# Cross-attention pipeline: start-up waits on token, row-placement and output-copy semaphores, with an initial credit for the output-copy count

A Trainium2 kernel in raw Bass, reviewed for correctness before it was run.

## The reference

~~~python
import numpy as np
import jax
import jax.numpy as jnp
def _softmax(x, axis=-1):
    return jax.nn.softmax(x, axis=axis)
def _gelu(x):
    return jax.nn.gelu(x, approximate=True)
def _silu(x):
    return jax.nn.silu(x)
def _sigmoid(x):
    return jax.nn.sigmoid(x)
def _layernorm(x, axis=-1, eps=1e-05):
    m = jnp.mean(x, axis=axis, keepdims=True)
    v = jnp.var(x, axis=axis, keepdims=True)
    return (x - m) / jnp.sqrt(v + eps)
def _scatter_add(tgt, idx, src, axis=0):
    return tgt.at[idx].add(src)
def _segment_sum(src, seg, n):
    return jax.ops.segment_sum(src, seg, n)
kernel_name = 'mk_decoder_preln_d1_seqx_r4_8d13db'
def setup_inputs(seed: int=0):
    np.random.seed(seed)
    _w = jnp.asarray
    def _rec_inputs():
        import jax
        import jax.numpy as jnp
        _rk = jax.random.key(seed)
        x = -0.0002928 + 1 * jax.random.normal(jax.random.fold_in(_rk, 1), (1, 2048, 256), jnp.float32)
        _lenS = 2048 - jax.random.randint(jax.random.fold_in(_rk, 7), (1,), 0, max(1, 2048 // 4) + 1, jnp.int32)
        _lenS2 = 1601 - jax.random.randint(jax.random.fold_in(_rk, 8), (1,), 0, max(1, 1601 // 4) + 1, jnp.int32)
        _ctx_1024P = jax.random.normal(jax.random.fold_in(_rk, 11), (1, 16, 256), jnp.float32)
        _ctx_1024c = jax.random.dirichlet(jax.random.fold_in(_rk, 511), 0.3 * jnp.ones((16,), jnp.float32), (1, 1601))
        _ctx_1024t = jnp.einsum('bsk,bkd->bsd', _ctx_1024c, _ctx_1024P)
        _ctx_1024t = _ctx_1024t * jax.lax.rsqrt(jnp.mean(jnp.square(_ctx_1024t)) + 1e-12) * 0.953939
        ctx_1024 = -1.39393e-06 + 0.999914 * (_ctx_1024t + 0.3 * jax.random.normal(jax.random.fold_in(_rk, 611), (1, 1601, 256), jnp.float32))
        _validS = jnp.arange(2048)[None, :] < _lenS[:, None]
        _validS2 = jnp.arange(1601)[None, :] < _lenS2[:, None]
        _causal = jnp.tril(jnp.ones((2048, 2048), dtype=bool))
        mask_BxS2_ik0 = jnp.where(jnp.broadcast_to(_validS2[:, :], (1, 1601)), 0, 1).astype(jnp.int32)
        return (x, ctx_1024, mask_BxS2_ik0)
    x, ctx_1024, mask_BxS2_ik0 = _rec_inputs()
    def _L0_attn_setup():
        import jax, jax.numpy as jnp
        import numpy as np
        def _rope_tables(T, d):
            half = d // 2
            i = jnp.arange(half, dtype=jnp.float32)
            theta = 10000.0 ** (-2.0 * i / d)
            m = jnp.arange(T, dtype=jnp.float32)[:, None]
            ang = m * theta[None, :]
            return (jnp.cos(ang), jnp.sin(ang))
        def _rotate(v, cos, sin):
            B, T, d = v.shape
            half = d // 2
            v2 = v.reshape(B, T, half, 2)
            even, odd = (v2[..., 0], v2[..., 1])
            c = cos[None, :, :]
            s = sin[None, :, :]
            new_even = even * c - odd * s
            new_odd = even * s + odd * c
            return jnp.stack([new_even, new_odd], axis=-1).reshape(B, T, d)
        key = jax.random.key(seed)
        k1, k2, k3, k4 = jax.random.split(key, 4)
        B, T, d = (4, 512, 256)
        x = jax.random.normal(k1, (B, T, d), dtype=jnp.float32)
        scale = 0.02
        Wq = jax.random.normal(k2, (d, d), dtype=jnp.float32) * scale
        Wk = jax.random.normal(k3, (d, d), dtype=jnp.float32) * scale
        Wv = jax.random.normal(k4, (d, d), dtype=jnp.float32) * scale
        return {'x': x, 'Wq': Wq, 'Wk': Wk, 'Wv': Wv}
    _L0_attn_all = _L0_attn_setup()
    _L0_attn_in = {k: v for k, v in _L0_attn_all.items() if k in ('Wq', 'Wk', 'Wv')}
    del _L0_attn_all
    def _L0_xattn_setup():
        import jax, jax.numpy as jnp
        import numpy as np
        B, SQ, SKV, D, H = (2, 512, 512, 256, 16)
        W = D // H
        def _heads(x):
            b, s, _ = x.shape
            return x.reshape(b, s, H, W).transpose(0, 2, 1, 3)
        key = jax.random.key(seed)
        ks = jax.random.split(key, 10)
        s = 1.0 / np.sqrt(D)
        return {'x_q': jax.random.normal(ks[0], (B, SQ, D), jnp.float32), 'x_k': jax.random.normal(ks[1], (B, SKV, D), jnp.float32), 'x_v': jax.random.normal(ks[2], (B, SKV, D), jnp.float32), 'mask': jax.random.randint(ks[3], (B, SKV), 0, 2, jnp.int32), 'Wq': jax.random.normal(ks[4], (D, D), jnp.float32) * s, 'bq': jnp.zeros((D,), jnp.float32), 'Wk': jax.random.normal(ks[5], (D, D), jnp.float32) * s, 'bk': jnp.zeros((D,), jnp.float32), 'Wv': jax.random.normal(ks[6], (D, D), jnp.float32) * s, 'bv': jnp.zeros((D,), jnp.float32)}
    _L0_xattn_all = _L0_xattn_setup()
    _L0_xattn_in = {k: v for k, v in _L0_xattn_all.items() if k in ('Wq', 'bq', 'Wk', 'bk', 'Wv', 'bv')}
    del _L0_xattn_all
    def _L0_ffn_setup():
        import jax, jax.numpy as jnp
        import numpy as np
        B, S, D_MODEL, D_HIDDEN = (4, 512, 256, 1024)
        def act_quant(x):
            scale = 127.0 / jnp.clip(jnp.max(jnp.abs(x), axis=-1, keepdims=True), 1e-05)
            return jnp.clip(jnp.round(x * scale), -128, 127) / scale
        def weight_quant(w):
            scale = 1.0 / jnp.clip(jnp.mean(jnp.abs(w)), 1e-05)
            return jnp.clip(jnp.round(w * scale), -1, 1) / scale
        def bit_linear(x, w):
            xq = x + jax.lax.stop_gradient(act_quant(x) - x)
            wq = w + jax.lax.stop_gradient(weight_quant(w) - w)
            return jnp.einsum('bsd,hd->bsh', xq, wq)
        def depthwise_conv1d(x_bcl, w, b):
            y = jax.lax.conv_general_dilated(x_bcl, w, window_strides=(1,), padding=[(1, 1)], dimension_numbers=('NCH', 'OIH', 'NCH'), feature_group_count=x_bcl.shape[1])
            return y + b[None, :, None]
        key = jax.random.key(seed)
        ks = jax.random.split(key, 5)
        lim1 = 1.0 / np.sqrt(D_MODEL)
        lim2 = 1.0 / np.sqrt(D_HIDDEN)
        limc = 1.0 / np.sqrt(3.0)
        return {'x': jax.random.normal(ks[0], (B, S, D_MODEL), dtype=jnp.float32), 'w1': jax.random.uniform(ks[1], (D_HIDDEN, D_MODEL), jnp.float32, -lim1, lim1), 'conv_w': jax.random.uniform(ks[2], (D_HIDDEN, 1, 3), jnp.float32, -limc, limc), 'conv_b': jax.random.uniform(ks[3], (D_HIDDEN,), jnp.float32, -limc, limc), 'w2': jax.random.uniform(ks[4], (D_MODEL, D_HIDDEN), jnp.float32, -lim2, lim2)}
    _L0_ffn_all = _L0_ffn_setup()
    _L0_ffn_in = {k: v for k, v in _L0_ffn_all.items() if k in ('w1', 'conv_w', 'conv_b', 'w2')}
    del _L0_ffn_all
    return {'x': x, 'ctx_1024': ctx_1024, 'mask_BxS2_ik0': mask_BxS2_ik0, 'L0_attn_Wq': _L0_attn_in['Wq'], 'L0_attn_Wk': _L0_attn_in['Wk'], 'L0_attn_Wv': _L0_attn_in['Wv'], 'L0_xattn_Wq': _L0_xattn_in['Wq'], 'L0_xattn_bq': _L0_xattn_in['bq'], 'L0_xattn_Wk': _L0_xattn_in['Wk'], 'L0_xattn_bk': _L0_xattn_in['bk'], 'L0_xattn_Wv': _L0_xattn_in['Wv'], 'L0_xattn_bv': _L0_xattn_in['bv'], 'L0_ffn_w1': _L0_ffn_in['w1'], 'L0_ffn_conv_w': _L0_ffn_in['conv_w'], 'L0_ffn_conv_b': _L0_ffn_in['conv_b'], 'L0_ffn_w2': _L0_ffn_in['w2']}
def reference(x, ctx_1024, mask_BxS2_ik0, L0_attn_Wq, L0_attn_Wk, L0_attn_Wv, L0_xattn_Wq, L0_xattn_bq, L0_xattn_Wk, L0_xattn_bk, L0_xattn_Wv, L0_xattn_bv, L0_ffn_w1, L0_ffn_conv_w, L0_ffn_conv_b, L0_ffn_w2):
    import jax
    import jax.numpy as jnp
    def _L0_attn_ref(x, Wq, Wk, Wv):
        import jax, jax.numpy as jnp
        import numpy as np
        def _rope_tables(T, d):
            half = d // 2
            i = jnp.arange(half, dtype=jnp.float32)
            theta = 10000.0 ** (-2.0 * i / d)
            m = jnp.arange(T, dtype=jnp.float32)[:, None]
            ang = m * theta[None, :]
            return (jnp.cos(ang), jnp.sin(ang))
        def _rotate(v, cos, sin):
            B, T, d = v.shape
            half = d // 2
            v2 = v.reshape(B, T, half, 2)
            even, odd = (v2[..., 0], v2[..., 1])
            c = cos[None, :, :]
            s = sin[None, :, :]
            new_even = even * c - odd * s
            new_odd = even * s + odd * c
            return jnp.stack([new_even, new_odd], axis=-1).reshape(B, T, d)
        B, T, d = x.shape
        cos, sin = _rope_tables(T, d)
        Q = jnp.einsum('btd,ed->bte', x, Wq)
        K = jnp.einsum('btd,ed->bte', x, Wk)
        V = jnp.einsum('btd,ed->bte', x, Wv)
        Qr = _rotate(Q, cos, sin)
        Kr = _rotate(K, cos, sin)
        scores = jnp.einsum('bqd,bkd->bqk', Qr, Kr) / jnp.sqrt(jnp.float32(d))
        mask = jnp.tril(jnp.ones((T, T), dtype=bool), k=1)
        scores = jnp.where(mask[None, :, :], scores, -jnp.inf)
        attn = jax.nn.softmax(scores, axis=-1)
        out = jnp.einsum('bqk,bkd->bqd', attn, V)
        return out
    def _L0_xattn_ref(x_q, x_k, x_v, mask, Wq, bq, Wk, bk, Wv, bv):
        import jax, jax.numpy as jnp
        import numpy as np
        B, SQ, SKV, D, H = (2, 512, 512, 256, 16)
        W = D // H
        def _heads(x):
            b, s, _ = x.shape
            return x.reshape(b, s, H, W).transpose(0, 2, 1, 3)
        q = _heads(x_q @ Wq.T + bq)
        k = _heads(x_k @ Wk.T + bk)
        v = _heads(x_v @ Wv.T + bv)
        scores = jnp.einsum('bhqw,bhkw->bhqk', q, k) / np.sqrt(W).astype(np.float32)
        m = mask[:, None, None, :].astype(scores.dtype)
        scores = scores - 10000.0 * (1.0 - m)
        p = jax.nn.softmax(scores, axis=-1)
        h = jnp.einsum('bhqk,bhkw->bhqw', p, v)
        return h.transpose(0, 2, 1, 3).reshape(x_q.shape[0], x_q.shape[1], D)
    def _L0_ffn_ref(x, w1, conv_w, conv_b, w2):
        import jax, jax.numpy as jnp
        import numpy as np
        B, S, D_MODEL, D_HIDDEN = (4, 512, 256, 1024)
        def act_quant(x):
            scale = 127.0 / jnp.clip(jnp.max(jnp.abs(x), axis=-1, keepdims=True), 1e-05)
            return jnp.clip(jnp.round(x * scale), -128, 127) / scale
        def weight_quant(w):
            scale = 1.0 / jnp.clip(jnp.mean(jnp.abs(w)), 1e-05)
            return jnp.clip(jnp.round(w * scale), -1, 1) / scale
        def bit_linear(x, w):
            xq = x + jax.lax.stop_gradient(act_quant(x) - x)
            wq = w + jax.lax.stop_gradient(weight_quant(w) - w)
            return jnp.einsum('bsd,hd->bsh', xq, wq)
        def depthwise_conv1d(x_bcl, w, b):
            y = jax.lax.conv_general_dilated(x_bcl, w, window_strides=(1,), padding=[(1, 1)], dimension_numbers=('NCH', 'OIH', 'NCH'), feature_group_count=x_bcl.shape[1])
            return y + b[None, :, None]
        h = bit_linear(x, w1)
        h = depthwise_conv1d(h.transpose(0, 2, 1), conv_w, conv_b)
        h = h.transpose(0, 2, 1)
        h = jax.nn.silu(h)
        return bit_linear(h, w2)
    x = x + _L0_attn_ref(_layernorm(x, axis=-1), L0_attn_Wq, L0_attn_Wk, L0_attn_Wv)
    x = x + _L0_xattn_ref(_layernorm(x, axis=-1), ctx_1024, ctx_1024, mask_BxS2_ik0, L0_xattn_Wq, L0_xattn_bq, L0_xattn_Wk, L0_xattn_bk, L0_xattn_Wv, L0_xattn_bv)
    x = x + _L0_ffn_ref(_layernorm(x, axis=-1), L0_ffn_w1, L0_ffn_conv_w, L0_ffn_conv_b, L0_ffn_w2)
    return x
_drawn_inputs = setup_inputs
def setup_inputs(seed=0):
    import zlib
    import numpy as np
    out = dict(_drawn_inputs(seed))
    spreads = {'L0_xattn_bq': (0.0, 0.449), 'L0_xattn_bk': (0.0, 0.8), 'L0_xattn_bv': (0.0, 0.1)}
    factors = {'L0_attn_Wq': 8.0, 'L0_attn_Wk': 8.0, 'L0_attn_Wv': 3.261}
    for name, (base, spread) in spreads.items():
        noise = np.random.default_rng([zlib.crc32(name.encode()), seed]).standard_normal(out[name].shape)
        drawn = base * np.exp(spread * noise) if base else spread * noise
        out[name] = jnp.asarray(drawn.astype(out[name].dtype))
    for name, factor in factors.items():
        out[name] = (out[name] * factor).astype(out[name].dtype)
    return out
~~~

## The kernel before

This version passed the check below.

Parts that the change does not touch are left out, as marked.

~~~python
from contextlib import ExitStack
import numpy as np
import concourse.bass as bass
from concourse import mybir
P = 128
T = 2048
D = 256
TILES = T // P
CH = D // P
S2 = 1601
KT = (S2 + P - 1) // P
LAST = S2 - (KT - 1) * P
H = 16
W = D // H
F = 1024
FT = F // P
BANK = 512
QB = T // BANK
HG = 4
GROUPS = H // HG
EPS = 1e-5
QMAX = 127.0
TINY = 1e-5
ROUND = 12582912.0
MASKED = -3.0e38
PARTS = 6
MASK_ROW = PARTS * W
C_ROW = MASK_ROW + 3
ROWS = C_ROW + 2
FW = 104
# ... lines 31 to 33 left out
ALU = mybir.AluOpType
ACT = mybir.ActivationFunctionType
AX = mybir.AxisListType
# ... lines 37 to 49 left out
def build(nc, x, ctx_in, mask, wa, wx, bx, w1, w2, cw, cb, cos, sin, out):
    with ExitStack() as whole:
        def sb(stack, name, shape, dt=F32):
            return stack.enter_context(nc.sbuf_tensor(name, shape, dt))
        def ps(stack, name, shape, dt=F32):
            return stack.enter_context(nc.psum_tensor(name, shape, dt))
        def sem(name):
            return whole.enter_context(nc.semaphore(name))
# ... lines 58 to 77 left out
        PER = TILES // QB
# ... lines 79 to 107 left out
        with ExitStack() as attn:
# ... lines 109 to 253 left out
            with ExitStack() as st:
# ... lines 255 to 273 left out
                SCALE = float(D) ** -0.5
# ... lines 275 to 381 left out
        with ExitStack() as cross:
# ... lines 383 to 385 left out
            with ExitStack() as st:
# ... lines 387 to 397 left out
                NFK = 5
# ... lines 399 to 430 left out
                NCG = len(ctx_groups) * CH
# ... lines 432 to 536 left out
                        for t in range(PER):
                            tt = tb * PER + t
                            nc.vector.tensor_scalar(normed[:, t, :], x_sb[:, tt, :], meanvar[:, tt, 0:1], rstd[:, tt:tt + 1],
                                                    ALU.subtract, ALU.mult).then_inc(normed2, 1)
                        for j in range(2):
                            n = 2 * tb + j
                            if n == 0:
                                v_steps.need(v_steps.n)
                                dve.wait_ge(bq_ready, 1)
                            dve.wait_ge(q_full, n + 1)
                            for t in range(2):
                                nc.vector.scalar_tensor_tensor(q_all[:, 2 * n + t, :], q_ps[n % 2][:, t * D:(t + 1) * D], W ** -0.5, bq_scaled[:],
                                                               ALU.mult, ALU.add).then_inc(q_ready, 1)
                @block.tensor
                def _(pe):
                    pe.wait_ge(ctx_loaded, 32)
                    for n in range(NCG):
                        a, b = ctx_groups[n // CH]
                        if n >= 2:
                            pe.wait_ge(tp_copied, n - 1)
                        for j in range(a, b):
                            k = keys_in(j)
                            last = nc.tensor.transpose(tp[n % 2][:, (j - a) * P:(j - a) * P + k], ctx_sb[0:k, j, n % CH * P:(n % CH + 1) * P],
                                                       ident[0:k, 0:k])
                        last.then_inc(tp_full, 1)
                    pe.wait_ge(tp_copied, NCG)
                    pe.wait_ge(wx_loaded, 32)
                    def feats(kt):
                        b = kt % NFK
                        pe.wait_ge(tok_ready, 3 * (kt + 1))
                        pe.wait_ge(mask_done, NFK + kt + 1)
                        for half in range(2):
                            n = 2 * kt + half
                            if n >= 2:
                                pe.wait_ge(kf_copied, n - 1)
                            for h in range(H // 2):
                                last = nc.tensor.transpose(kf_ps[n % 2][0:ROWS, h, :], key_tok[b][:, half * H // 2 + h, 0:ROWS], ident_b[:])
                            last.then_inc(kf_full, 1)
                    for kt in range(KT):
                        k = keys_in(kt)
                        if kt >= 2:
                            pe.wait_ge(kv_read, 2 * (kt - 1))
                        for c in range(CH):
                            last = nc.tensor.matmul(kv_ps[kt % 2][0:k, :], ctxT[:, c, kt * P:kt * P + k],
                                                    wx_sb[:, c, 1:3, :].rearrange("p a d -> p (a d)"), start=c == 0, stop=c == CH - 1)
                        last.then_inc(kv_full, 1)
                        if kt >= 3:
                            feats(kt - 3)
                    for kt in range(KT - 3, KT):
                        feats(kt)
                    for tb in range(QB):
                        pe.wait_ge(normed2, PER * (tb + 1))
                        for c in range(CH):
                            n = NCG + tb * CH + c
                            pe.wait_ge(tp_copied, n - 1)
                            transpose_group(pe, normed, tp[n % 2], c, 0).then_inc(tp_full, 1)
                        pe.wait_ge(tp_copied, NCG + CH * (tb + 1))
                        for j in range(2):
                            n = 2 * tb + j
                            if n >= 2:
                                pe.wait_ge(q_ready, 2 * (n - 1))
                            for t in range(2):
                                for c in range(CH):
                                    last = nc.tensor.matmul(q_ps[n % 2][:, t * D:(t + 1) * D], normedT[:, c, (2 * j + t) * P:(2 * j + t + 1) * P],
                                                            wx_sb[:, c, 0, :], start=c == 0, stop=c == CH - 1)
                            last.then_inc(q_full, 1)
            cross_attention(nc, x_sb, key_feats, values_sb, q_all, ident, ident_b, sb, ps, sem, v_steps, p_steps)
        feed_forward(nc, x_sb, out, ident, ident_b, w1q, w2q, wmean, cw_sb, cb_sb, meanvar, rstd, std, sb, ps, sem, v_steps,
                     norm_stats, norm_root)
STEPS = KT
UNITS = 2 * STEPS * GROUPS
CHUNKS = 4
NMAX = BANK // P * HG * CHUNKS
def chunk(c):
    edges = [0] + [S2 - (S2 // CHUNKS) * (CHUNKS - 1 - i) for i in range(CHUNKS)]
    return slice(edges[c], edges[c + 1])
def max_share(k):
    n = STEPS - 3
    return range(NMAX * k // n, NMAX * (k + 1) // n) if k < n else range(0)
def misc_events(block_is_last):
    order = []
    for g in range(GROUPS):
        if g:
            order.append(("out", g - 1))
        two = not block_is_last or g + 2 < GROUPS
        if two:
            order.append(("feats", g, 0))
        if not block_is_last or g + 1 < GROUPS:
            order.append(("max", g))
        if two:
            order.append(("feats", g, 1))
    order.append(("out", GROUPS - 1))
    return {e: n for n, e in enumerate(order)}
def cross_attention(nc, x_sb, key_feats, values_sb, q_all, ident, ident_b, sb, ps, sem, v_steps, p_steps):
    QT = BANK // P
    with ExitStack() as st:
        q_feats = [sb(st, f"q_feats{g}", [P, HG, BANK], BF16) for g in range(GROUPS)]
        q_tok = sb(st, "q_tok", [P, QT, HG, FW], BF16)
        q_rest = sb(st, "q_rest", [P, QT, HG * W])
        q_rest2 = sb(st, "q_rest2", [P, QT, HG * W])
        probs = [sb(st, f"xprobs{i}", [P, 2, BANK]) for i in range(4)]
        part_max = sb(st, "part_max", [P, QT * HG, CHUNKS])
        neg_max = sb(st, "xneg_max", [P, QT, HG])
        neg_rest = sb(st, "neg_rest", [P, QT, HG])
        max_tok = sb(st, "max_tok", [P, QT, 2, HG], BF16)
        max_rows = sb(st, "max_rows", [2 * HG, BANK], BF16)
        outT = sb(st, "outT", [P, BANK])
        total_inv = sb(st, "xtotal_inv", [P, QT, HG])
        normal = sb(st, "normal", [P, QT, HG, W])
        s_ps = [ps(st, f"xs_ps{i}", [P, 2, BANK]) for i in range(2)]
        m_ps = [ps(st, f"m_ps{i}", [P, BANK]) for i in range(2)]
        o_ps = ps(st, "xo_ps", [P, BANK])
        misc = ps(st, "misc", [P, BANK])
        misc_b = misc[:].bitcast(BF16)
        tok_ready = sem("q_tok_ready")
        tok_used = sem("q_tok_used")
        q_feats_ready = sem("q_feats_ready")
        scores_ready = sem("scores_ready")
        exps_done = sem("exps_done")
        values_done = sem("values_done")
        out_copied = sem("out_copied")
        max_mm = sem("max_mm")
        max_read = sem("max_read")
        max_tok_ready = sem("max_tok_ready")
        max_rows_ready = sem("max_rows_ready")
        max_placed = sem("max_placed")
        misc_full = sem("misc_full")
        misc_free = sem("misc_free")
        total_ready = sem("total_ready")
        normal_ready = sem("normal_ready")
        x2_ready = sem("x2_ready")
        neg_ready = sem("neg_ready")
        parts_ready = sem("parts_ready")
        pool_held = sem("pool_held")
        block = st.enter_context(nc.Block())
        CREDIT = 2
        PRO = 5
        normal_events = misc_events(False)
        last_events = misc_events(True)
        NEV = len(normal_events)
        class At:
            def __init__(self, qb):
                last = isinstance(qb, int)
                self.qb, self.last = qb, last
                self.it = qb * GROUPS
                self.unit = qb * UNITS
                self.step = qb * (STEPS * GROUPS)
                self.mx = qb * (NMAX * GROUPS) + NMAX
                self.ev = qb * NEV + PRO
                self.events = last_events if last else normal_events
            def misc(self, *e):
                return self.ev + self.events[e]
        def run_blocks(engine, body):
            with engine.Fori(0, QB - 1) as qb:
                body(At(qb))
            body(At(QB - 1))
        def tokens_of(qb, d, g):
            n = g + d
            return (qb + n // GROUPS) * QT, n % GROUPS
        @block.gpsimd
        def _(pool):
            p_steps.then(nc.gpsimd.memset(q_tok[:], 1.0))
            def hold(on, value):
                pool.wait_ge(on, value)
                pool.sem_inc(pool_held, 1)
            def split(t0, g, count):
                heads = slice(g * HG * W, (g + 1) * HG * W)
                src = q_all[:, bass.ds(t0, QT), heads]
                def parts(n, m=1):
                    return q_tok[:, :, :, n * W:(n + m) * W].rearrange("p t h w -> p (t h) w")
                hold(tok_used, count)
                nc.gpsimd.tensor_copy(q_tok[:, :, :, 0:W], src.rearrange("p t (h w) -> p t h w", h=HG)).then_inc(parts_ready, 1)
                hold(parts_ready, count * 4 + 1)
                nc.gpsimd.tensor_tensor(q_rest[:].rearrange("p t (h w) -> p t h w", h=HG), src.rearrange("p t (h w) -> p t h w", h=HG),
                                        q_tok[:, :, :, 0:W], ALU.subtract).then_inc(parts_ready, 1)
                nc.gpsimd.tensor_copy(parts(1), parts(0)).then_inc(tok_ready, 1)
                nc.gpsimd.tensor_copy(parts(2), parts(0)).then_inc(tok_ready, 1)
                hold(parts_ready, count * 4 + 2)
                nc.gpsimd.tensor_copy(q_tok[:, :, :, 3 * W:4 * W], q_rest[:].rearrange("p t (h w) -> p t h w", h=HG)).then_inc(parts_ready, 1)
                hold(parts_ready, count * 4 + 3)
                nc.gpsimd.tensor_tensor(q_rest2[:].rearrange("p t (h w) -> p t h w", h=HG), q_rest[:].rearrange("p t (h w) -> p t h w", h=HG),
                                        q_tok[:, :, :, 3 * W:4 * W], ALU.subtract).then_inc(parts_ready, 1)
                nc.gpsimd.tensor_copy(parts(4), parts(3)).then_inc(tok_ready, 1)
                hold(parts_ready, count * 4 + 4)
                nc.gpsimd.tensor_copy(q_tok[:, :, :, 5 * W:6 * W], q_rest2[:].rearrange("p t (h w) -> p t h w", h=HG)).then_inc(tok_ready, 1)
            split(0, 0, 0)
            split(0, 1, 1)
            def body(at):
                for g in range(GROUPS):
                    if not at.last or g + 2 < GROUPS:
                        t0, gg = tokens_of(at.qb, 2, g)
                        split(t0, gg, at.it + g + 2)
            run_blocks(pool, body)
        @block.sync
        def _(sp):
            def place(g, count):
                sp.wait_ge(max_rows_ready, count + 1)
                for j in range(2):
                    sp.dma_start(q_feats[g][C_ROW + j:C_ROW + j + 1, :, :], max_rows[j * HG:(j + 1) * HG, :]).then_inc(max_placed, 16)
            place(0, 0)
            def body(at):
                for g in range(GROUPS):
                    if not at.last or g + 1 < GROUPS:
                        place((g + 1) % GROUPS, at.it + g + 1)
            run_blocks(sp, body)
        @block.scalar
        def _(act):
            act.sem_inc(exps_done, CREDIT)
            act.sem_inc(misc_free, 1)
            def feats(g, r, event):
                act.wait_ge(misc_full, event + 1)
                nc.scalar.activation(q_feats[g][0:C_ROW, 2 * r:2 * r + 2, :], misc_b[0:C_ROW, :].rearrange("p (h n) -> p h n", h=2),
                                     ACT.Copy).then_inc(misc_free, 1)
            def rows(count, event):
                act.wait_ge(misc_full, event + 1)
                act.wait_ge(max_placed, count * 32)
                nc.scalar.activation(max_rows[:], misc_b[0:2 * HG, 0:BANK], ACT.Copy).then_inc(misc_free, 1)
                act.wait_ge(misc_free, event + 2)
                act.sem_inc(max_rows_ready, 1)
            feats(0, 0, 0)
            feats(0, 1, 1)
            rows(0, 2)
            feats(1, 0, 3)
            feats(1, 1, 4)
            def body(at):
                for g in range(GROUPS):
                    for k in range(STEPS):
                        n = g * STEPS + k
                        keys = keys_in(k)
                        for j in range(2):
                            u = 2 * n + j
                            act.wait_ge(scores_ready, at.unit + u + 1)
                            act.wait_ge(values_done, at.step + n + 1)
                            nc.scalar.activation(probs[u % 4][0:keys, :, :], s_ps[u % 2][0:keys, :, :], ACT.Exp).then_inc(exps_done, 1)
                        if g and k == 0:
                            copy_out(at, g - 1)
                        if not at.last or g + 2 < GROUPS:
                            if k == STEPS - 3:
                                feats((g + 2) % GROUPS, 0, at.misc("feats", g, 0))
                            if k == STEPS - 1:
                                feats((g + 2) % GROUPS, 1, at.misc("feats", g, 1))
                        if k == STEPS - 2 and (not at.last or g + 1 < GROUPS):
                            rows(at.it + g + 1, at.misc("max", g))
                copy_out(at, GROUPS - 1)
            def copy_out(at, g):
                act.wait_ge(values_done, at.step + (g + 1) * STEPS + CREDIT)
                nc.scalar.activation(outT[:], o_ps[:], ACT.Copy).then_inc(out_copied, 1)
            run_blocks(act, body)
        @block.vector
        def _(dve):
            dve.sem_inc(max_read, CREDIT)
            def maxes(js, base):
                for j in js:
                    c = chunk(j % CHUNKS)
                    h, t = j // (CHUNKS * QT), j // CHUNKS % QT
                    dve.wait_ge(max_mm, base + j + 1)
                    nc.vector.tensor_reduce(part_max[:, t * HG + h, j % CHUNKS:j % CHUNKS + 1], m_ps[j % 2][:, 0:c.stop - c.start], AX.X,
                                            ALU.max).then_inc(max_read, 1)
            def finish_max(base, count):
                dve.wait_ge(max_read, base + NMAX + CREDIT)
                nc.vector.tensor_reduce(neg_max[:], part_max[:].rearrange("p (t h) c -> p t h c", t=QT), AX.X, ALU.max, negate=True).then_inc(neg_ready, 1)
                dve.wait_ge(neg_ready, count * 3 + 1)
                nc.vector.tensor_copy(max_tok[:, :, 0, :], neg_max[:]).then_inc(neg_ready, 1)
                dve.wait_ge(neg_ready, count * 3 + 2)
                nc.vector.tensor_tensor(neg_rest[:], neg_max[:], max_tok[:, :, 0, :], ALU.subtract).then_inc(neg_ready, 1)
                dve.wait_ge(neg_ready, count * 3 + 3)
                nc.vector.tensor_copy(max_tok[:, :, 1, :], neg_rest[:]).then_inc(max_tok_ready, 1)
            def residual(at, g):
                event = at.misc("out", g)
                count = at.it + g
                view = misc[:].rearrange("p (t h w) -> p t h w", t=QT, h=HG)
                dve.wait_ge(misc_full, event + 1)
                nc.vector.reciprocal(total_inv[:], view[:, :, :, W]).then_inc(total_ready, 1)
                dve.wait_ge(total_ready, count + 1)
                nc.vector.tensor_tensor(normal[:], view[:, :, :, 0:W], total_inv[:].rearrange("p t (h a) -> p t h a", a=1).to_broadcast([P, QT, HG, W]),
                                        ALU.mult).then_inc(misc_free, 1)
                dve.wait_ge(misc_free, event + 2)
                heads = x_sb[:, bass.ds(at.qb * QT, QT), g * HG * W:(g + 1) * HG * W]
                nc.vector.tensor_tensor(heads, heads, normal[:].rearrange("p t h w -> p t (h w)"), ALU.add).then_inc(x2_ready, 1)
            maxes(range(NMAX), 0)
            finish_max(0, 0)
            def body(at):
                for g in range(GROUPS):
                    ahead = not at.last or g + 1 < GROUPS
                    base = at.mx + g * NMAX
                    for k in range(STEPS):
                        if g and k == 2:
                            residual(at, g - 1)
                        if ahead:
                            maxes(max_share(k), base)
                    if ahead:
                        finish_max(base, at.it + g + 1)
                residual(at, GROUPS - 1)
            run_blocks(dve, body)
        @block.tensor
        def _(pe):
            pe.sem_inc(values_done, CREDIT)
            def feats(g, r, count, event):
                pe.wait_ge(tok_ready, 4 * (count + 1))
                pe.wait_ge(misc_free, event + 1)
                for h in range(2):
                    for t in range(QT):
                        last = nc.tensor.transpose(misc_b[0:C_ROW, (h * QT + t) * P:(h * QT + t + 1) * P], q_tok[:, t, 2 * r + h, 0:C_ROW], ident_b[:])
                last.then_inc(misc_full, 1)
                if r:
                    pe.wait_ge(misc_full, event + 1)
                    pe.sem_inc(tok_used, 1)
            def max_rows_up(count, event):
                pe.wait_ge(max_tok_ready, count + 1)
                pe.wait_ge(misc_free, event + 1)
                for t in range(QT):
                    last = nc.tensor.transpose(misc_b[0:2 * HG, t * P:(t + 1) * P], max_tok[:, t, :, :].rearrange("p j h -> p (j h)"), ident_b[:])
                last.then_inc(misc_full, 1)
            def maxes(js, g, base):
                for j in js:
                    c = chunk(j % CHUNKS)
                    h, t = j // (CHUNKS * QT), j // CHUNKS % QT
                    pe.wait_ge(max_read, base + j + 1)
                    nc.tensor.matmul(m_ps[j % 2][:, 0:c.stop - c.start], q_feats[g][0:C_ROW, h, t * P:(t + 1) * P],
                                     key_feats[0:C_ROW, g * HG + h, c], start=True, stop=True).then_inc(max_mm, 1)
            def outs(at, g):
                pe.wait_ge(out_copied, at.it + g + 1)
                pe.wait_ge(misc_free, at.misc("out", g) + 1)
                for t in range(QT):
                    last = nc.tensor.transpose(misc[:, t * P:(t + 1) * P], outT[:, t * P:(t + 1) * P], ident[:])
                last.then_inc(misc_full, 1)
            feats(0, 0, 0, 0)
            feats(0, 1, 0, 1)
            pe.wait_ge(misc_free, 3)
            maxes(range(NMAX), 0, 0)
            max_rows_up(0, 2)
            feats(1, 0, 1, 3)
            feats(1, 1, 1, 4)
            pe.wait_ge(misc_free, 6)
            def scores(at, g, k):
                keys = keys_in(k)
                if k == 0:
                    pe.wait_ge(max_placed, (at.it + g + 1) * 32)
                for j in range(2):
                    u = 2 * (g * STEPS + k) + j
                    pe.wait_ge(exps_done, at.unit + u + 1)
                    for i in range(2):
                        h = 2 * j + i
                        last = nc.tensor.matmul(s_ps[u % 2][0:keys, i, :], key_feats[0:ROWS, g * HG + h, k * P:k * P + keys],
                                                q_feats[g][0:ROWS, h, :], start=True, stop=True)
                    last.then_inc(scores_ready, 1)
            def values(at, g, k):
                keys = keys_in(k)
                n = g * STEPS + k
                pe.wait_ge(exps_done, at.unit + 2 * n + 2 + CREDIT)
                if k == 0:
                    pe.wait_ge(out_copied, at.it + g)
                for h in range(HG):
                    last = nc.tensor.matmul(o_ps[h * 32:(h + 1) * 32, :], values_sb[0:keys, k, g * HG + h, :], probs[(2 * n + h // 2) % 4][0:keys, h % 2, :],
                                            start=k == 0, stop=k == STEPS - 1, tile_position=(0, h * 32))
                last.then_inc(values_done, 1)
            def body(at):
                before = None
                for g in range(GROUPS):
                    two = not at.last or g + 2 < GROUPS
                    ahead = not at.last or g + 1 < GROUPS
                    for k in range(STEPS):
                        scores(at, g, k)
                        if g and k == 2:
                            outs(at, g - 1)
                        if two and k == STEPS - 3:
                            feats((g + 2) % GROUPS, 0, at.it + g + 2, at.misc("feats", g, 0))
                        if two and k == STEPS - 1:
                            feats((g + 2) % GROUPS, 1, at.it + g + 2, at.misc("feats", g, 1))
                        if ahead:
                            if k == 0:
                                pe.wait_ge(misc_free, at.ev + 1) if g == 0 else pe.wait_ge(misc_free, at.misc("feats", g - 1, 1) + 2)
                            maxes(max_share(k), (g + 1) % GROUPS, at.mx + g * NMAX)
                            if k == STEPS - 2:
                                max_rows_up(at.it + g + 1, at.misc("max", g))
                        if before:
                            values(at, *before)
                        before = (g, k)
                values(at, *before)
                outs(at, GROUPS - 1)
            run_blocks(pe, body)
def feed_forward(nc, x_sb, out, ident, ident_b, w1q, w2q, wmean, cw_sb, cb_sb, meanvar, rstd, std, sb, ps, sem, v_steps,
                 norm_stats, norm_root):
    PER = TILES // QB
    HALF = T // 2
    with ExitStack() as ffn:
        act_out = sb(ffn, "act_out", [P, FT, T])
        levelsT = sb(ffn, "levelsT", [P, CH, T], BF16)
        scale_bc = sb(ffn, "scale_bc", [P, T])
        biggest = sb(ffn, "biggest", [P, T])
        peak = sb(ffn, "peak", [P, TILES])
        quant = sb(ffn, "quant", [P, TILES])
        dequant = sb(ffn, "dequant", [P, TILES])
        spread = sb(ffn, "spread", [P, TILES, P])
        def scales(src_peak, n):
            v_steps.then(nc.vector.tensor_scalar(peak[:], src_peak, TINY, None, ALU.max))
            v_steps.then(nc.vector.reciprocal(quant[:], peak[:]))
            v_steps.then(nc.vector.tensor_scalar(quant[:], quant[:], QMAX, None, ALU.mult))
            v_steps.then(nc.vector.tensor_scalar(dequant[:], peak[:], 1.0 / QMAX, wmean[:, n:n + 1], ALU.mult, ALU.mult))
        def spread_rows(src, ready):
            nc.vector.tensor_copy(spread[:], src[:].rearrange("p (t a) -> p t a", a=1).to_broadcast([P, TILES, P])).then_inc(ready, 1)
        def transpose_tiles(bank, src, t0):
            for t in range(PER):
                last = nc.tensor.transpose(bank[:, t * P:(t + 1) * P], src[:, t0 + t, :], ident[:])
            return last
        with ExitStack() as st:
            normed = sb(st, "normed5", [P, TILES, D])
            levels = sb(st, "levels", [P, TILES, D], BF16)
            raw_peak = sb(st, "raw_peak", [P, TILES])
            tp = [ps(st, f"tp5_{i}", [P, BANK]) for i in range(4)]
            lt = [ps(st, f"lt{i}", [P, HALF], BF16) for i in range(4)]
            var3 = sem("var3_ready")
            std3 = sem("std3_ready")
            levels_ready = sem("levels_ready")
            spread_ready = sem("spread_ready")
            tp_full = sem("tp5_full")
            tp_copied = sem("tp5_copied")
            block = st.enter_context(nc.Block())
            @block.vector
            def _(dve):
                norm_stats(dve, var3)
                for c in range(QB):
                    part = slice(c * PER, (c + 1) * PER)
                    dve.wait_ge(std3, c + 1)
                    v_steps.then(nc.vector.reciprocal(rstd[:, part], std[:, part]))
                    for t in range(c * PER, (c + 1) * PER):
                        n = v_steps.mark(nc.vector.tensor_scalar(normed[:, t, :], x_sb[:, t, :], meanvar[:, t, 0:1], rstd[:, t:t + 1],
                                                                 ALU.subtract, ALU.mult))
                    v_steps.need(n)
                    n = v_steps.mark(nc.vector.tensor_reduce(raw_peak[:, part], normed[:, part, :], AX.X, ALU.max, apply_absolute_value=True))
                v_steps.need(n)
                scales(raw_peak[:], 0)
                spread_rows(dequant, spread_ready)
                for t in range(TILES + 1):
                    if t < TILES:
                        n = v_steps.mark(nc.vector.tensor_scalar(normed[:, t, :], normed[:, t, :], quant[:, t:t + 1], ROUND, ALU.mult, ALU.add))
                    if t:
                        v_steps.need(n - (t < TILES))
                        nc.vector.tensor_scalar(levels[:, t - 1, :], normed[:, t - 1, :], ROUND, None, ALU.subtract).then_inc(levels_ready, 1)
            @block.scalar
            def _(act):
                norm_root(act, var3, std3)
                for n in range(QB):
                    act.wait_ge(tp_full, n + 1)
                    nc.scalar.activation(scale_bc[:, n * BANK:(n + 1) * BANK], tp[n][:], ACT.Copy).then_inc(tp_copied, 1)
                for n in range(2 * CH):
                    act.wait_ge(tp_full, QB + n + 1)
                    half, c = n // CH, n % CH
                    nc.scalar.activation(levelsT[:, c, half * HALF:(half + 1) * HALF], lt[n][:], ACT.Copy).then_inc(tp_copied, 1)
            @block.tensor
            def _(pe):
                pe.wait_ge(spread_ready, 1)
                for n in range(QB):
                    transpose_tiles(tp[n], spread, n * PER).then_inc(tp_full, 1)
                for n in range(2 * CH):
                    half, c = n // CH, n % CH
                    pe.wait_ge(levels_ready, TILES // 2 * (half + 1))
                    for t in range(TILES // 2):
                        last = nc.tensor.transpose(lt[n][:, t * P:(t + 1) * P], levels[:, half * TILES // 2 + t, c * P:(c + 1) * P], ident_b[:])
                    last.then_inc(tp_full, 1)
        with ExitStack() as st:
            hidden = [sb(st, f"hidden{i}", [P, T + 2]) for i in range(2)]
            conv = [sb(st, f"conv{i}", [P, T]) for i in range(2)]
            magnitude = sb(st, "magnitude", [P, T])
            h_ps = [ps(st, f"h_ps{i}", [P, T]) for i in range(2)]
            edges = sem("edges_clear")
            h_full = sem("h_full")
            h_copied = sem("h_copied")
            h_scaled = sem("h_scaled")
            centre = sem("conv_centre")
            conv_left = sem("conv_left")
            conv_done = sem("conv_done")
            silu_done = sem("silu_done")
            biggest_done = sem("biggest_done")
            magnitude_ready = sem("magnitude_ready")
            block = st.enter_context(nc.Block())
            @block.tensor
            def _(pe):
                for f in range(FT):
                    if f >= 2:
                        pe.wait_ge(h_copied, f - 1)
                    for tb in range(QB):
                        for c in range(CH):
                            last = nc.tensor.matmul(h_ps[f % 2][:, tb * BANK:(tb + 1) * BANK], w1q[:, c, f * P:(f + 1) * P],
                                                    levelsT[:, c, tb * BANK:(tb + 1) * BANK], start=c == 0, stop=c == CH - 1)
                    last.then_inc(h_full, 1)
            @block.scalar
            def _(act):
                for s in range(FT + 2):
                    if s < FT:
                        f = s
                        act.wait_ge(h_full, f + 1)
                        if f >= 2:
                            act.wait_ge(conv_done, f - 1)
                            act.wait_ge(centre, f - 1)
                        nc.scalar.activation(hidden[f % 2][:, 1:T + 1], h_ps[f % 2][:], ACT.Copy).then_inc(h_copied, 1)
                    if 1 <= s <= FT:
                        f = s - 1
                        act.wait_ge(h_scaled, f + 1)
                        if f >= 2:
                            act.wait_ge(silu_done, f - 1)
                        nc.scalar.activation(conv[f % 2][:], hidden[f % 2][:, 1:T + 1], ACT.Identity, bias=cb_sb[:, f:f + 1],
                                             scale=cw_sb[:, f, 1:2]).then_inc(centre, 1)
                    if s >= 2:
                        f = s - 2
                        act.wait_ge(conv_done, f + 1)
                        nc.scalar.activation(act_out[:, f, :], conv[f % 2][:], ACT.Silu).then_inc(silu_done, 1)
                        act.wait_ge(silu_done, f + 1)
                        dst = magnitude if f else biggest
                        if f >= 2:
                            act.wait_ge(biggest_done, f - 1)
                        nc.scalar.activation(dst[:], act_out[:, f, :], ACT.Abs).then_inc(magnitude_ready, 1)
            @block.gpsimd
            def _(pool):
                for i in range(2):
                    nc.gpsimd.memset(hidden[i][:, 0:1], 0.0).then_inc(edges, 1)
                    nc.gpsimd.memset(hidden[i][:, T + 1:T + 2], 0.0).then_inc(edges, 1)
                for f in range(FT):
                    pool.wait_ge(h_copied, f + 1)
                    mid = hidden[f % 2][:, 1:T + 1]
                    nc.gpsimd.tensor_tensor(mid, mid, scale_bc[:], ALU.mult).then_inc(h_scaled, 1)
            @block.vector
# ... lines 1059 to 1153 left out
def kernel(**inputs):
# ... lines 1155 to 1182 left out
    for name, value in arrays.items():
        value = np.ascontiguousarray(value)
        feed[name + "_dram"] = value
        args[name] = nc.dram_tensor(name + "_dram", value.shape, mybir.dt.from_np(value.dtype), kind="ExternalInput").ap()
    out = nc.dram_tensor("out_dram", (T, D), F32, kind="ExternalOutput").ap()
# ... lines 1188 to 1191 left out
~~~

## The change

The change removes waits that ask a semaphore to reach zero at the start of the cross-attention pipeline. Where the count is a Python constant, as in the first `split` and the first `rows`, the wait is left out. Where the count comes from the loop register, `out_copied` receives one initial credit from the Scalar engine and both Tensor-engine waits on it rise by one, so every remaining wait names a positive value.

~~~diff
--- before.py
+++ after.py
@@ -703,9 +703,10 @@
                 heads = slice(g * HG * W, (g + 1) * HG * W)
                 src = q_all[:, bass.ds(t0, QT), heads]
                 def parts(n, m=1):
                     return q_tok[:, :, :, n * W:(n + m) * W].rearrange("p t h w -> p (t h) w")
-                hold(tok_used, count)
+                if not isinstance(count, int) or count:
+                    hold(tok_used, count)
                 nc.gpsimd.tensor_copy(q_tok[:, :, :, 0:W], src.rearrange("p t (h w) -> p t h w", h=HG)).then_inc(parts_ready, 1)
                 hold(parts_ready, count * 4 + 1)
                 nc.gpsimd.tensor_tensor(q_rest[:].rearrange("p t (h w) -> p t h w", h=HG), src.rearrange("p t (h w) -> p t h w", h=HG),
                                         q_tok[:, :, :, 0:W], ALU.subtract).then_inc(parts_ready, 1)
@@ -742,15 +743,17 @@
         @block.scalar
         def _(act):
             act.sem_inc(exps_done, CREDIT)
             act.sem_inc(misc_free, 1)
+            act.sem_inc(out_copied, 1)
             def feats(g, r, event):
                 act.wait_ge(misc_full, event + 1)
                 nc.scalar.activation(q_feats[g][0:C_ROW, 2 * r:2 * r + 2, :], misc_b[0:C_ROW, :].rearrange("p (h n) -> p h n", h=2),
                                      ACT.Copy).then_inc(misc_free, 1)
             def rows(count, event):
                 act.wait_ge(misc_full, event + 1)
-                act.wait_ge(max_placed, count * 32)
+                if not isinstance(count, int) or count:
+                    act.wait_ge(max_placed, count * 32)
                 nc.scalar.activation(max_rows[:], misc_b[0:2 * HG, 0:BANK], ACT.Copy).then_inc(misc_free, 1)
                 act.wait_ge(misc_free, event + 2)
                 act.sem_inc(max_rows_ready, 1)
             feats(0, 0, 0)
@@ -854,9 +857,9 @@
                     pe.wait_ge(max_read, base + j + 1)
                     nc.tensor.matmul(m_ps[j % 2][:, 0:c.stop - c.start], q_feats[g][0:C_ROW, h, t * P:(t + 1) * P],
                                      key_feats[0:C_ROW, g * HG + h, c], start=True, stop=True).then_inc(max_mm, 1)
             def outs(at, g):
-                pe.wait_ge(out_copied, at.it + g + 1)
+                pe.wait_ge(out_copied, at.it + g + 2)
                 pe.wait_ge(misc_free, at.misc("out", g) + 1)
                 for t in range(QT):
                     last = nc.tensor.transpose(misc[:, t * P:(t + 1) * P], outT[:, t * P:(t + 1) * P], ident[:])
                 last.then_inc(misc_full, 1)
@@ -884,9 +887,9 @@
                 keys = keys_in(k)
                 n = g * STEPS + k
                 pe.wait_ge(exps_done, at.unit + 2 * n + 2 + CREDIT)
                 if k == 0:
-                    pe.wait_ge(out_copied, at.it + g)
+                    pe.wait_ge(out_copied, at.it + g + 1)
                 for h in range(HG):
                     last = nc.tensor.matmul(o_ps[h * 32:(h + 1) * 32, :], values_sb[0:keys, k, g * HG + h, :], probs[(2 * n + h // 2) % 4][0:keys, h % 2, :],
                                             start=k == 0, stop=k == STEPS - 1, tile_position=(0, h * 32))
                 last.then_inc(values_done, 1)
~~~

## The check

The check is the build for the chip, then a run in the instruction-level simulator with its race detector on. The run must end, and the outputs must be finite and agree with the reference within bounds. The ways it can end:

A. it passes
B. a data race: two accesses to the same memory (SBUF, PSUM or DRAM) that nothing orders, a PSUM bank conflict among them
C. a semaphore race: a wait that different increments can meet, or an increment or clear that is not ordered with a wait and can change what the wait sees
D. deadlock or hang: instructions wait on each other for ever, whether the build finds the cycle, the simulator stops, or the run times out
E. NaN or inf turns up in an output or on the way
F. wrong values: finite, but they differ from the reference by more than the check allows
G. a read of memory that was never written or still holds another tile's data, or an access out of bounds
H. the build refuses the kernel: no space, an operand or instruction that the hardware rules do not allow, or a check of the builder such as low-precision accumulation
I. the chip stops the program with an error

## The review, before the run

**`out_copied` counts (least trusted place).** The increments are now one credit, `act.sem_inc(out_copied, 1)`, plus one per `copy_out`. The shown code has two waits on this semaphore, in `outs` and `values`, and both are shifted by one. The semaphore is local to `cross_attention`, so the omitted parts cannot hold a third.
- `values` at k == 0 for block qb, group g needs `4*qb + g` earlier copies. It now waits for `at.it + g + 1`, which is the credit plus those copies.
- `outs(at, g)` needs copy `4*qb + g` itself, so `4*qb + g + 1` copies. It now waits for `at.it + g + 2`. Correct.
- At qb=0, g=0 the wait of 1 is met by the credit alone, so the pipeline starts. At qb=0, g=3, `outs` waits for 5 after four copies. At qb=1, g=0, `values` also waits for 5. In the last block `at.it` is 12, so the final `outs` waits for 17 against 1 + 16 increments. Nothing is short and nothing is met early.

**Semaphore race on the credit.** The credit is a sequencer increment and the later ones come from activations, all on the Scalar engine. The first `copy_out` waits `values_done >= at.step + STEPS + CREDIT`. That needs the values of group 0, which themselves waited for `out_copied >= 1`. The credit therefore causally precedes the first engine increment.

Copy g+1 needs all values of group g+1. The Tensor engine issues the last of those after `outs(at, g)`, which runs at k == 2. So a later copy cannot meet an earlier wait. `exps_done` and `misc_free` already receive Scalar credits in the version that passed.

**`o_ps` and `outT`.** `o_ps` is restarted by `values` at k == 0, and the copy it waits for is the same one as before. `outT` is read by `outs` after the same copy as before. Its reuse by the next `copy_out` stays ordered by `values_done`, because `outs(g)` precedes the last values of group g+1 in the Tensor queue. Across the block edge, `outs(at, GROUPS - 1)` precedes the next body.

**First `split`.** The dropped `hold(tok_used, 0)` waited for nothing. The memset of `q_tok` is ordered with the first `tensor_copy` by `p_steps.then(...)`. The helper's body is not shown, but `scales` chains dependent operations through `v_steps.then`, so `then` must include the wait. `q_all` was written in an earlier `Block`, as before.

The hold's other effect, `pool.sem_inc(pool_held, 1)`, also disappears once. No wait in the function names `pool_held`, so its total is irrelevant. The remaining holds on `parts_ready` are unchanged.

**Guard condition.** `not isinstance(count, int) or count` skips only a Python zero. In the `Fori` body the count is an expression, so the wait stays. `At` already uses the same type test on `qb`. In the unrolled last block the counts are at least 13 for `rows` and 14 for `split`. `split(0, 1, 1)` still waits for `tok_used >= 1`, which protects `q_tok` while group 0 is transposed.

**First `rows`.** `max_placed >= 0` was empty. No earlier DMA reads `max_rows`, and the wait on `misc_full` that guards the PSUM read remains. Later calls keep `count * 32`, matching two DMAs of 16 each.

**Deadlock.** The credit is issued at the top of the Scalar stream before any wait, so no new cycle appears. The remaining waits keep their positions.

**Build, shapes, numerics.** No operand, tile, bank or dtype changes. The dynamic wait expressions have the same form with a different constant. The arithmetic is untouched, so values should match the version that passed.

Chances: A 95%, B 1%, C 1.5%, D 1%, E 0.2%, F 0.4%, G 0.2%, H 0.6%, I 0.1%.

Forecast: A

## The result

The version passed the check.

## Which parts matter

Each of these was run through the same check:

- the change without its part at lines 752 to 752 (from `act.wait_ge(max_placed, count * 32)`) of the kernel before: passed the check
- the change without its part at lines 858 to 858 (from `pe.wait_ge(out_copied, at.it + g + 1)`) of the kernel before: failed with a data race ("RaceCondition: Single-core race (core 0) / WRITE(outT) without proper synchronization with prior op READ(outT) which is PE instruction #1693, but this WRITE is only synchronized with PE instructions through #1692. / Prior Instruction I-7546 :  PE Matmult wait:S[misc_free]>=R[PE_tmp_7543] out=[dt.float32@misc_set:[[512, 128], [1, 128]]] in=[dt.float32@ident_set:[[128, 128], [1, 128]], dt.float32@outT_set:[[512, 128], [1, 128]]] start_tensor_calc=True stop_tensor_calc=True is_transpose=True tile_size=(128, 128) tile_position=(0, 0) ")
- the change without its part at lines 888 to 888 (from `pe.wait_ge(out_copied, at.it + g)`) of the kernel before: failed with a data race ("PsumBankConflict: PSUM bank conflict (core 0): PE WRITE(xo_ps) and the earlier Activation READ(xo_ps) both use PSUM bank 6, partitions 0-31, and nothing orders them: the earlier instruction is Activation instruction #187 and engine PE is only synchronized with Activation instructions through #186. Two engines may not access one 2048-byte PSUM bank within the same 32-partition quadrant at the same time, reads included and whether or not their bytes overlap (here partitions 0-127 on Activation and 0-31 on PE): the bank is one single-ported RAM per partitio")

## Why

**The credit and the two waits move together.** `act.sem_inc(out_copied, 1)` adds one to a count that otherwise rises only in `copy_out`, through `.then_inc(out_copied, 1)`. Both waits on the semaphore rise by one: `at.it + g + 1` in `values` and `at.it + g + 2` in `outs`. Each still stands for the same number of finished copies as before. In the last block `at.it` is 12, so the final `outs` waits for 17, which is the credit plus 16 copies.

**`o_ps` rests on the wait in `values`.** The Scalar engine reads `o_ps` in `copy_out`, and the Tensor engine restarts it at k == 0 of the next group with `start=k == 0`. Without that part, `values(g, 0)` waits for `at.it + g`. The credit then stands in for the newest copy, so for g of 1 or more the restart may overlap the copy of group g - 1; at g = 0 of a later block the closing `outs` of the block before has already waited for that copy. The run shows it: "PE WRITE(xo_ps) and the earlier Activation READ(xo_ps) both use PSUM bank 6". The Tensor engine is ordered one Activation instruction short, through #186 and not #187. Partitions 0-31 fit the first head's matmul, at `o_ps[h * 32:(h + 1) * 32, :]` with h = 0.

**`outT` rests on the wait in `outs`, and in code order only for a block's last group.** In `body`, `values(at, *before)` runs one step late, so `values(g, 0)` comes at k == 1. Its wait already covers the copy of group g - 1. `outs(at, g - 1)` follows at k == 2 and gains no new order from its own wait.

The closing `outs(at, GROUPS - 1)` has no such `values` before it; only its own wait orders it after copy 3. With the old value the credit meets that wait after three of the block's four copies. The transposes may then read `outT` before `copy_out(at, GROUPS - 1)` writes it.

The run without this part reports that pair: "WRITE(outT) without proper synchronization with prior op READ(outT)". The write is synchronised through #1692 and the read is #1693. That fits a last `values` matmul, which `copy_out` does wait for, followed directly by a first transpose. The `misc_free` wait in that message is held in a register, so the transpose is in the `Fori` body. Naming the last group is an inference from code order.

**The credit is needed.** Not run: without it, the Tensor engine reaches `values(at, 0, 0)` at k == 1 of the first group and waits for `out_copied >= 1`. The Scalar engine passes two steps on `CREDIT`, then stops at k == 2: it waits first for `scores_ready >= 5`, whose scores stand after that `values` call in the Tensor stream, and then for `values_done >= 3`. It comes to its first `copy_out` only later in its stream, so the two would wait for each other.

**The `max_placed` guard does not decide the result.** The change without the `max_placed` guard also passed: a wait for `count * 32` with a count of 0 is met at once. The guard on `hold(tok_used, count)` was not run alone. It removes a wait for 0 and one increment of `pool_held`, which nothing in `cross_attention` waits on. Counts that are loop expressions fail `isinstance(count, int)`, so their waits stay.

**Not settled.** The runs do not show what the zero-valued waits cost or whether removing them has any benefit.

## On a chip

The pass leaves open the timing on a chip and whether a wait for zero ever mattered there; nothing shown speaks to either. The credit is a sequencer increment, and the Trainium skill's PSUM page warns that such an increment does not signal that earlier engine work has finished; here it announces no data, so the code does not rely on that. The same page says a collision on one bank and quadrant raises an error on hardware and mostly corrupts the read, so the order on `o_ps` matters there too.

## The review in hindsight

The review was right. The deciding step was counting `out_copied` as the credit plus the copies, then checking each shifted wait with numbers, up to 17 against 1 + 16. The two runs with a wait left unshifted confirm that both shifts are needed.

One step was true but said less than the code shows. "`outs(at, g)` needs copy `4*qb + g` itself" treats all groups alike. `values(g, 0)` runs at k == 1 and already orders the copy for every `outs` at k == 2, so the `outs` wait carries the load only at the block's end. The statement that `outs(at, g)` "runs at k == 2" also passes over that closing call, though the block edge is covered later. Neither changes the forecast.

## What to carry to other kernels

When a semaphore gets an initial credit that is meant only to keep its waits positive, list every wait on it and check that each has risen by the same amount; a credit that stands for free slots, like `CREDIT` on `exps_done` here, is counted differently per wait. With a credit of one, a wait left behind can be met one event early: in these runs that gave a data race on the copied buffer and a PSUM bank conflict on the accumulator. Check the first and last event of each block separately, because a wait that is redundant in the middle may be the only order at the edge.
